# A change to a kernel

A Trainium2 kernel in raw Bass. Each change is traced through the code before it is run; then its result is given, and at the end why.

## The inputs

From the reference program:

~~~python
kernel_name = 'mk_adaln_d1_jaxref_r4_0504c2'
~~~

The reference program's inputs, by name, type and shape:

~~~text
L0_attn_x: float32 [2, 2048, 256]
L0_attn_w_attn: float32 [256, 2056]
L0_attn_w_proj: float32 [1024, 256]
L0_attn_ln_w: float32 [64]
L0_ffn_Wr: float32 [8, 256]
L0_ffn_W1: float32 [8, 256, 1024]
L0_ffn_b1: float32 [8, 1024]
L0_ffn_W2: float32 [8, 1024, 256]
L0_ffn_b2: float32 [8, 256]
L0_ffn_fw1: float32 [256, 1024]
L0_ffn_fb1: float32 [1024]
L0_ffn_fw2: float32 [1024, 256]
L0_ffn_fb2: float32 [256]
L0_c: float32 [2, 256]
L0_wmod: float32 [256, 1536]
~~~

## The kernel

This version passes the check below. Parts that the changes do not touch are left out, as marked.

~~~python
from contextlib import ExitStack
import concourse.bass as bass
from concourse import mybir
from concourse.alu_op_type import AluOpType as ALU
F32 = mybir.dt.float32
F32R = mybir.dt.float32r
U32 = mybir.dt.uint32
I32 = mybir.dt.int32
ACT = mybir.ActivationFunctionType
AX = mybir.AxisListType
P = 128
B, T, D = 2, 2048, 256
NTOK = B * T
NT = T // P
NTT = NTOK // P
KD = D // P
HEADS, KVH, HD = 16, 8, 64
QW, KW = HEADS * HD, KVH * HD
QKV = QW + 2 * KW
PAIRS = B * KVH
TB = 512
NB = T // TB
ST = TB // P
E, INNER, CAP = 8, 1024, 1280
KI = INNER // P
GATE_BIAS = 6.906768
LN_EPS = 1e-5
CREDIT = 16
def ready(k):
    return k + (CREDIT + 1)
def free(k, depth):
    return k + (CREDIT + 1 - depth)
class Program:
    def __init__(self, nc, ctx, tag):
        self.nc, self.ctx, self.tag, self.sems = nc, ctx, tag, []
    def sbuf(self, name, shape, dt=F32):
        return self.ctx.enter_context(self.nc.sbuf_tensor(f"{self.tag}_sb_{name}", shape, dt))
    def psum(self, name, shape, dt=F32):
        return self.ctx.enter_context(self.nc.psum_tensor(f"{self.tag}_ps_{name}", shape, dt))
    def sem(self, name):
        self.sems.append(self.nc.alloc_semaphore(f"{self.tag}_{name}"))
        return self.sems[-1]
def apart(eng, keep):
    eng.sem_inc(keep.passed, 1)
class Chain:
    def __init__(self, eng, sem, base=0):
        self.eng, self.sem, self.base, self.n = eng, sem, base, 0
# ... lines 48 to 62 left out
def rows_memory(nc, ctx):
    rows = Keep()
    m = Program(nc, ctx, "rows")
    rows.silu = m.sbuf("silu", [P, B, KD, P])
    rows.w = m.sbuf("w", [P, KD, 6 * D])
    rows.w_in = m.sem("w_in")
# ... lines 69 to 113 left out
def project(nc, keep, early, x, q_rows, k_rows, v_cent, gate_logit):
    with ExitStack() as ctx:
# ... lines 116 to 162 left out
        def _(sp):
            for s in r_st + v_st + g_st:
                sp.sem_inc(s, 1)
            def rows(n, c):
                b, t = n // NT, n % NT
                dst, h0 = (k_rows, 0) if c == 0 else (q_rows, 8 * (c - 1))
                sp.wait_ge(rT_done, ready(n * 3 + c))
                apart(sp, keep)
                sp.dma_start(dst[b, h0:h0 + 8, :, bass.ds(t * P, P)].rearrange("(c hh) d t -> (hh d) c t", hh=2),
                             rT[:, c, :, :]).then_inc(r_st[c], 16)
# ... lines 173 to 192 left out
        def _(act):
# ... lines 194 to 198 left out
            def modulate(n, p):
# ... lines 200 to 203 left out
                for k in range(KD):
                    last = nc.scalar.activation(h[:, p, k, :], px[:, k, :], ACT.Identity,
                                                scale=keep.scale1[:, n // NT, k:k + 1], bias=keep.shift1[:, n // NT, k:k + 1])
# ... lines 207 to 353 left out
        def _(pe):
# ... lines 355 to 367 left out
            def chunk(n, p, c, first):
# ... lines 369 to 374 left out
                at = slice(cols[c], cols[c] + 512)
# ... lines 376 to 398 left out
            def turn(n, p, this, before, after):
                if this:
                    pe.wait_ge(h_done, ready(n))
                    pe.wait_ge(gate_out, free(n, 1))
                    for k in range(KD):
                        last = nc.tensor.matmul(pg[:, :], w[:, k, QKV:QKV + KVH], h[:, p, k, :], start=(k == 0), stop=(k == KD - 1))
                    last.then_inc(gate_mm, 1)
                    chunk(n, p, 0, not before)
                if before:
                    rotated(n - 1, 1 - p, 1)
                if this:
                    chunk(n, p, 1, not before)
                if before:
                    rotated(n - 1, 1 - p, 2)
                if this:
                    chunk(n, p, 2, not before)
                if after:
                    transpose_in(n + 1, 1 - p)
                if this:
                    chunk(n, p, 3, not before)
# ... lines 419 to 421 left out
def first_pair_memory(nc, ctx):
    first = Keep()
    m = Program(nc, ctx, "first")
    first.q = m.sbuf("q", [P, T])
    first.k = m.sbuf("k", [P, T])
    first.v = m.sbuf("v", [P, NT, HD])
    first.pair_in = m.sem("pair_in")
    return first
def load_pair(sp, b, j, q_rows, k_rows, v_cent, q_sb, k_sb, v_sb, pair_in):
    sp.dma_start(q_sb[:, :], q_rows[b, bass.ds(j * 2, 2), :, :].rearrange("h d t -> (h d) t")).then_inc(pair_in, 16)
    for half in range(2):
        sp.dma_start(k_sb[half * HD:(half + 1) * HD, :], k_rows[b, j, :, :]).then_inc(pair_in, 16)
    sp.dma_start(v_sb[:, :, :], v_cent[b, j, :, :, :]).then_inc(pair_in, 16)
def decays(nc, keep, first, rows, used_up, gate_logit, half_log, q_rows, k_rows, v_cent):
    CH = P // PAIRS
    CL = T // CH
    with ExitStack() as ctx:
        m = Program(nc, ctx, "dec")
# ... lines 440 to 450 left out
        row_mm, row_done = m.sem("row_mm"), m.sem("row")
# ... lines 452 to 455 left out
        def _(sp):
            sp.dma_start(g["x"][:, :], gate_logit.rearrange("b h (c t) -> (b h c) t", t=CL)).then_inc(x_in, 16)
            load_pair(sp, 0, 0, q_rows, k_rows, v_cent, first.q, first.k, first.v, first.pair_in)
            sp.wait_ge(sum_done, 1)
            sp.dma_start(half_log.rearrange("r (c t) -> (r c) t", t=CL), g["sc"][:, :]).then_inc(stored, 16)
# ... lines 461 to 465 left out
        def _(act):
            def copy_row(i):
                b, n = chunks[i]
                act.wait_ge(row_mm, i + 1)
                nc.scalar.activation(keep.mod[:, b, 2 * n:2 * n + 2, :], pr[i % RR][:, :].rearrange("p (s d) -> p s d", s=2),
                                     ACT.Copy).then_inc(row_done, 1)
            act.wait_ge(mag_done, 1)
            nc.scalar.activation(g["e"][:, :], g["mag"][:, :], ACT.Exp, scale=-1.0).then_inc(e_done, 1)
# ... lines 474 to 478 left out
            for i in range(CL // P):
                nc.scalar.activation(keep.neg_half[:, :, i::CL // P],
                                     pn[i][:, :].rearrange("p (r c) -> p r c", r=PAIRS), ACT.Copy, scale=-1.0)
# ... lines 482 to 501 left out
            nc.vector.tensor_copy(tot[:, :], g["mag"][:, CL - 1:CL]).then_inc(scan_done, 1)
            dve.wait_ge(carry_mm, 1)
            c.link(nc.vector.tensor_copy(tot[:, :], pt[:, :]))
            nc.vector.tensor_scalar(g["sc"][:, :], g["mag"][:, :], tot[:, :], None, ALU.add).then_inc(sum_done, 1)
        @block.tensor
        def _(pe):
            def row(i):
                b, n = chunks[i]
                if i >= RR:
                    pe.wait_ge(row_done, i - RR + 1)
                for k in range(KD):
                    last = nc.tensor.matmul(pr[i % RR][:, :], rows.silu[:, b, k, :], rows.w[:, k, n * RW:(n + 1) * RW],
                                            start=(k == 0), stop=(k == KD - 1))
                last.then_inc(row_mm, 1)
            pe.wait_ge(rows.w_in, 16)
            for i in range(RR):
                row(i)
            pe.wait_ge(scan_done, 1)
            nc.tensor.matmul(pt[:, :], keep.before[:, :], tot[:, :], start=True, stop=True).then_inc(carry_mm, 1)
            pe.wait_ge(sum_done, 1)
            for i in range(CL // P):
                last = nc.tensor.transpose(pn[i][:, :], g["sc"][:, i * P:(i + 1) * P], keep.ident[:, :])
# ... lines 524 to 602 stand in the diff
        k_sb = [first.k, m.sbuf("k1", [P, T])]
        v_sb = [first.v, m.sbuf("v1", [P, NT, HD])]
        hb = [m.sbuf(f"hb{i}", [P, T]) for i in range(2)]
        nh = m.sbuf("nh", [P, 2, NT])
# ... lines 607 to 887 stand in the diff
        w_raw = m.sbuf("w_raw", [P, KVH, D])
        w = m.sbuf("w", [P, KVH, D])
        basis_sb = m.sbuf("basis", [P, P])
        lnw = m.sbuf("lnw", [P, 1])
        wr = m.sbuf("wr", [P, KD, E])
        wr_raw = m.sbuf("wr_raw", [E, D])
        nT = m.sbuf("nT", [P, 2, KVH, P])
        xt = m.sbuf("xt", [P, 2, D])
        num = m.sbuf("num", [P, 2, HEADS, HD])
        sq = m.sbuf("sq", [P, HEADS, HD - 1])
        red = m.sbuf("red", [P, 5, HEADS])
        rinv = m.sbuf("rinv", [P, 2, HEADS])
        y = m.sbuf("y", [P, 2, HEADS, HD])
        yT = m.sbuf("yT", [P, 2, KVH, P])
        gx = m.sbuf("gx", [P, 2, D])
        st6 = m.sbuf("st6", [P, 6])
        mv = m.sbuf("mv", [P, 2, 2])
        rs = m.sbuf("rs", [P, 2, 2])
        xn = m.sbuf("xn", [P, 2, D])
        hs = m.sbuf("hs", [P, 2, D])
        h_st = m.sbuf("h_st", [P, 2, D])
        hT = m.sbuf("hT", [P, 2, KD, P])
        eps = m.sbuf("eps", [P, 1])
        pn = m.psum("pn", [P, HEADS, HD])
        py = m.psum("py", [P, KVH, P])
# ... lines 913 to 916 left out
        w_in, scaled, fold_mm, folded, wr_mm, wr_done, eps_done = (
            m.sem(s) for s in ("w_in", "scaled", "fold_mm", "folded", "wr_mm", "wr", "eps"))
# ... lines 919 to 921 left out
        n_mm, num_done, sq_done, var_done, std_done, r_done, y_done, y_mm, yT_done, a_mm = (
            m.sem(s) for s in ("n_mm", "num", "sq", "var", "std", "r", "y", "y_mm", "yT", "a_mm"))
        gx_done, x1_done, var2_done, std2_done, xn_done, hs_done, h2_done, h_mm, hT_done, l_mm, l_done, head_chain, norm_chain, mod_chain = (
            m.sem(s) for s in ("gx", "x1", "var2", "std2", "xn", "hs", "h2", "h_mm", "hT", "l_mm", "l", "head_chain", "norm_chain", "mod_chain"))
        ROW_OPS = 9
        x_t = x.rearrange("b (t p) d -> (b t) p d", p=P)
        num_t = num_rows.rearrange("(b j) p (t c) -> b t p j c", j=KVH, c=P)
        block = ctx.enter_context(nc.Block())
        def turns(eng, turn, fold=None):
# ... lines 931 to 935 left out
            with eng.Fori((LAST + 1) // 2, NTT // 2) as it:
# ... lines 937 to 941 left out
        def _(sp):
            for p in range(2):
                sp.sem_inc(h_out[p], 1)
                sp.sem_inc(n_in[p], 1)
                sp.sem_inc(x_in[p], 1)
# ... lines 947 to 953 left out
            def turn(n, p, there):
                if there[0]:
                    m_ = (n + 2) % NTT
                    sp.wait_ge(n_mm, ready(n))
                    apart(sp, keep)
                    sp.dma_start(nT[:, p, :, :], num_t[m_ // NT, m_ % NT]).then_inc(n_in[p], 16)
                if there[5]:
                    sp.wait_ge(h2_done, ready(n - 5))
                    apart(sp, keep)
                    sp.dma_start(h2_rows[n - 5], h_st[:, 1 - p, :]).then_inc(h_out[1 - p], 16)
                if there[4]:
                    sp.wait_ge(x1_done, ready(n - 4))
                    apart(sp, keep)
# ... lines 967 to 973 left out
        def _(act):
            for s in (sq_done, std_done, yT_done, std2_done, hT_done):
                act.sem_inc(s, CREDIT)
            act.wait_ge(eps_done, 1)
            def turn(n, p, there):
                if there[7]:
                    act.wait_ge(h_mm, ready(n - 7))
                    act.wait_ge(l_mm, free(n - 7, 2))
                    nc.scalar.activation(hT[:, 1 - p, :, :], ph[:, :, :], ACT.Copy).then_inc(hT_done, 1)
                if there[2]:
                    act.wait_ge(y_mm, ready(n - 2))
                    act.wait_ge(a_mm, free(n - 2, 2))
                    nc.scalar.activation(yT[:, p, :, :], py[:, :, :], ACT.Copy).then_inc(yT_done, 1)
                if there[0]:
                    act.wait_ge(num_done, ready(n))
                    act.wait_ge(var_done, free(n, 1))
                    nc.scalar.activation(sq[:, :, :], num[:, p, :, 0:HD - 1], ACT.Square).then_inc(sq_done, 1)
                if there[5]:
                    act.wait_ge(var2_done, ready(n - 5))
                    nc.scalar.activation(rs[:, 1 - p, 0:1], mv[:, 1 - p, 1:2], ACT.Sqrt, bias=eps[:, 0:1]).then_inc(std2_done, 1)
# ... lines 994 to 998 left out
        def _(pool):
            for s in (y_done, x1_done, hs_done, h2_done):
                pool.sem_inc(s, CREDIT)
            nc.gpsimd.memset(eps[:, 0:1], LN_EPS).then_inc(eps_done, 1)
            def turn(n, p, there):
                if there[4]:
# ... lines 1005 to 1007 left out
                    nc.gpsimd.tensor_tensor(keep.x1[:, n - 4, :], xt[:, p, :], gx[:, p, :], ALU.add).then_inc(x1_done, 1)
                if there[5]:
# ... lines 1010 to 1015 left out
                    pool.wait_ge(h_mm, free(n - 5, 2))
# ... lines 1017 to 1026 left out
        def _(dve):
# ... lines 1028 to 1053 left out
            def turn(n, p, there):
# ... lines 1055 to 1061 left out
                if there[0]:
                    b, t = n // NT, n % NT
                    row_max = keep.row_max[:, bass.ds(b * KVH, KVH), t, :]
# ... lines 1065 to 1151 left out
def choose(nc, keep, lanes, upto, total):
    SH = [P, NTT, E]
    FAR = float(1 << 20)
    with ExitStack() as ctx:
# ... lines 1156 to 1167 left out
        place = m.sbuf("place", SH)
# ... lines 1169 to 1173 left out
        x1_st, c_in, diff_done, exp_done, elig_done, count_mm, lost_done, lost_mm, chain = (
# ... lines 1175 to 1177 left out
        def _(sp):
            sp.dma_start(tri_raw[:, :], upto).then_inc(c_in, 16)
            sp.dma_start(keep.lanes[:, :], lanes).then_inc(c_in, 16)
            rows = total.rearrange("(n p) d -> p n d", p=P)
# ... lines 1182 to 1256 left out
def experts(nc, keep, w1, b1, w2, b2, token, spare, h2_rows, total):
    XT = CAP // P
# ... lines 1259 to 1264 left out
    CH = 4
# ... lines 1266 to 1268 left out
    with ExitStack() as ctx:
# ... lines 1270 to 1293 left out
        t_in, prep_done, hot_done, token_done, weight_done, turn_mm, list_mm, read_done, add_done, all_added, chain, sum_done = (
# ... lines 1295 to 1299 left out
        with ExitStack() as until_listed:
# ... lines 1301 to 1306 left out
            part = ml.sbuf("part", [P, 2, 2 * NTT])
# ... lines 1308 to 1343 left out
        def _(pool):
# ... lines 1345 to 1365 left out
            with pool.Fori(0, E // 2) as it:
                for G, p, g in both:
# ... lines 1368 to 1385 left out
                    for c in ((0, 1), (), (2, 3), ())[g] if g < 4 else ():
                        k, at = cuts[c]
# ... lines 1388 to 1395 left out
        def _(act):
# ... lines 1397 to 1400 left out
            def fetch(e, c):
                k, at = cuts[c]
# ... lines 1403 to 1409 left out
            def round_off(p, c, arrived):
                k, at = cuts[c]
# ... lines 1412 to 1420 left out
            with act.Fori(0, E // 2) as it:
                for G, p, g in both:
# ... lines 1423 to 1429 left out
                    for k in range(KI):
# ... lines 1431 to 1434 left out
                        nc.scalar.activation(h[:, k, :], p1[(G * KI + k) % RING][:, :], ACT.Gelu,
                                             bias=b1_cols[:, bass.ds(e * KI + k, 1)]).then_inc(up_done, 1)
# ... lines 1437 to 1439 left out
                    for t in range(g * GT, (g + 1) * GT):
                        act.wait_ge(y_done, free(e * XT + t, YR))
                        apart(act, keep)
                        nc.scalar.activation(gate[:, (p * XT + t) % YR, :], keep.mod[:, 1, 5, :], ACT.Copy,
                                             scale=weight[:, 1, bass.ds(e * XT + t, 1)]).then_inc(gate_done, 1)
# ... lines 1445 to 1449 left out
        def _(dve):
# ... lines 1451 to 1454 left out
            place = keep.place[:, :, :].rearrange("p n k -> p (n k)")
# ... lines 1456 to 1469 left out
            for b in range(B):
                with dve.Fori(0, TURNS // LR) as it:
                    for i in range(LR):
                        u = b * TURNS + it * LR + i
                        at = bass.ds(u * CH, CH)
# ... lines 1475 to 1630 left out
        st = m.sem("st")
# ... lines 1632 to 1735 left out
def build(nc, dr):
    with ExitStack() as ctx:
        keep = Keep()
        m = Program(nc, ctx, "keep")
        keep.weight = m.sbuf("weight", [P, NTT, 2])
        keep.place = m.sbuf("place", [P, NTT, 2])
        keep.lanes = m.sbuf("lanes", [P, P])
        keep.plain = m.sbuf("plain", [P, NTT])
        keep.flag = m.sbuf("flag", [P, 1], I32)
        keep.ident = m.sbuf("ident", [P, P])
        keep.before = m.sbuf("before", [P, P])
        keep.mod = m.sbuf("mod", [P, B, 6, D])
        keep.sign = m.sbuf("sign", [P, D])
        keep.shift1 = m.sbuf("shift1", [P, B, KD])
        keep.scale1 = m.sbuf("scale1", [P, B, KD])
        keep.neg_half = m.sbuf("neg_half", [P, PAIRS, NT])
        keep.row_max = m.sbuf("row_max", [P, PAIRS, NT, 2])
        keep.logits = m.sbuf("logits", [P, NTT, E])
        scratch = lambda name, shape: nc.dram_tensor(name, shape, F32, kind="Internal").ap()
        q_rows = scratch("q_rows", (B, HEADS, HD, T))
        k_rows = scratch("k_rows", (B, KVH, HD, T))
        v_cent = scratch("v_cent", (B, KVH, P, NT, HD))
        gate_logit = scratch("gate_logit", (B, KVH, T))
        half_log = scratch("half_log", (PAIRS, T))
        num_rows = scratch("num_rows", (PAIRS, P, T))
        keep.passed = m.sem("passed")
# ... lines 1762 to 1772 left out
        total = scratch("total", (NTOK + CAP, D))
# ... lines 1774 to 1791 left out
    scale = HD ** -0.5
# ... lines 1793 to 1796 left out
    before = ((r[:, None] // ch == r[None, :] // ch) & (r[:, None] < r[None, :])).astype(np.float32)
# ... lines 1798 to 1821 left out
~~~

## The check

Each version is built for the chip and then run in the instruction-level simulator with its race detector on. The run must end, and the outputs must be finite and agree with the reference within bounds. A version can fail by a data race, a semaphore race, a deadlock, NaN or inf, wrong values, a read of memory that it has not written, or a refusal by the build. The simulator fills memory that was never written with NaN and refuses most reads of bytes that still belong to an earlier tile. The race detector takes semaphore waits and drains, with what follows from them, as order. Queue order serves between TensorE's matmuls and transposes, except in the row-tile case below; on another engine it does not order a compute instruction's write after an earlier compute instruction's read, whatever the distance. It also counts as data races, when nothing orders them, two engines on one PSUM bank and 32-partition quadrant, reads included; two matmuls from different row tiles of one tiling mode into one bank and quadrant; and two Pool instructions in which different Q7 cores both read or both write the same 16 partitions, the cores being counted from each operand's start partition. A wait on an engine's compute instruction covers its earlier compute instructions. Most reads of SBUF or PSUM bytes last written under another tensor's name are refused, padding included.

## Change 1, to the kernel above

~~~diff
--- before.py
+++ after.py
@@ -524,79 +524,95 @@
             last.then_inc(turned, 1)
             for i in range(RR, len(chunks)):
                 row(i)
-LATE = (2, 1)
-LATE_AT = (3, 6)
-OWN_0_AT = (5, 7, 9, 11)
-OWN_3_AT = 2
-MAX_0_AT = 5
-MAX_3_AT = 1
-SQUARES = 8
+GUARD = 1e-15
 AHEAD = 3
-LAG = 4.5
-GUARD = 1e-15
-def attention_steps():
-    off = {i: [("off", i, s) for s in range(ST * i)] for i in range(1, NB)}
-    diag = {i: [("diag", i, j) for j in range(ST)] for i in range(NB)}
-    steps = []
-    for n, st in enumerate(off[3]):
-        if n in LATE_AT:
-            steps.append(("max", LATE[LATE_AT.index(n)], 0))
-        steps.append(st)
-        if n in OWN_0_AT:
-            steps.append(diag[0][OWN_0_AT.index(n)])
-    for n, st in enumerate(off[2]):
-        steps.append(st)
-        if OWN_3_AT <= n < OWN_3_AT + ST:
-            steps.append(diag[3][n - OWN_3_AT])
-        if n == MAX_0_AT:
-            steps.append(("max", 0, 0))
-    for n, st in enumerate(off[1]):
-        steps.append(st)
-        steps.append(diag[2][n])
-        if n == MAX_3_AT:
-            steps.append(("max", 3, 0))
-    return steps + diag[1]
+PATTERN = ("o1 d3 o1 d3 x0 o1 d3 o1 d3 "
+           "o2 o2 d1 o2 d1 o2 x3 o2 d1 o2 d1 o2 o2 "
+           "o3 d2 o3 d2 o3 x1 o3 d2 o3 d2 o3 o3 d0 o3 d0 x2 o3 o3 d0 o3 d0 o3")
+CARRIED = ("d3", "x3", "x0")
+def attention_places():
+    kinds, count, pattern = {"o": "off", "d": "diag", "x": "max"}, {}, []
+    for word in PATTERN.split():
+        s = count.get(word, 0)
+        count[word] = s + 1
+        pattern.append((word in CARRIED, kinds[word[0]], int(word[1]), s))
+    N = len(pattern)
+    place = {}
+    for body in range(PAIRS + 1):
+        for n, (carried, kind, i, s) in enumerate(pattern):
+            q = body - carried
+            if 0 <= q < PAIRS:
+                place[q, kind, i, s] = body * N + n
+    return N, place
+class Order:
+    def __init__(self, places):
+        self.ops = sorted(places, key=lambda op: (places[op], op))
+        self.rank = {op: k for k, op in enumerate(self.ops)}
+    def count(self, op):
+        return self.rank[op] + 1
+    def __iter__(self):
+        return iter(self.ops)
 def attend(nc, keep, first, q_rows, k_rows, v_cent, half_log, num_rows):
-    steps = attention_steps()
-    N = len(steps)
-    squares = [n for n in range(N) if steps[n][0] != "max"]
-    diags = [n for n in range(N) if steps[n][0] == "diag"]
-    maxes = [n for n in range(N) if steps[n][0] == "max"]
-    sq_of = {n: g for g, n in enumerate(squares)}
-    own_of = {n: d for d, n in enumerate(diags)}
-    m_of = {n: r for r, n in enumerate(maxes)}
-    NS, ND = len(squares), len(diags)
-    def due(n):
-        d = n + (AHEAD + 0.5 if steps[n][0] == "off" else LAG)
-        return min(d if int(d) % 2 else d + 1, N + AHEAD - 0.7)
-    use_order = sorted(squares, key=lambda n: (due(n), n))
-    use_of = {n: u for u, n in enumerate(use_order)}
-    done_order = (0, 3, 2, 1)
-    done_of = {i: d for d, i in enumerate(done_order)}
-    last_off = {i: n for n in range(N) for k, i, _ in [steps[n]] if k == "off"}
-    last_use = {i: n for n in use_order for k, i, _ in [steps[n]]}
-    after = {n: [] for n in range(N)}
-    at = {st: n for n, st in enumerate(steps)}
-    for j in range(ST):
-        after[at["off", 3, 1 + j]].append(("decay", 0, j))
-        after[at[("off", 3, 6 + 2 * j) if j < 3 else ("off", 2, 1)]].append(("decay", 3, j))
-        after[at["off", 2, 4 + j]].append(("decay", 2, j))
-        after[at[("off", 1, 1 + j) if j < 3 else ("diag", 2, 3)]].append(("decay", 1, j))
-    after[at["off", 1, 3]].append(("factors",))
-    A, R, SR = SQUARES, 3, 3
-    decay_base = {0: 0, 3: ST, 2: 2 * ST, 1: 3 * ST}
-    assert N % 2 == 0 and NS % A == 0 and list(decay_base) == list(done_order)
-    assert all(sq_of[n] < sq_of[k] for n, k in zip(diags, diags[1:]))
-    def et_slot(i, p):
-        return (NB - 1 - i + p) % 2
-    def slot(n):
-        return n % SR
-    def slot_before(n):
-        return (n - SR, 0) if n >= SR else (max(k for k in range(N) if slot(k) == slot(n)), 1)
-    def own_slot(i):
-        return done_of[i] % 2
-    def acc_slot(i, p):
-        return {3: (0, 0), 0: (1, 2), 2: (2, 1), 1: (1, 2)}[i][p]
+    N, place = attention_places()
+    OFFS, OWNS = (1, 2, 3), (3, 1, 2, 0)
+    A, SR = 8, 3
+    offs = [op for op in place if op[1] == "off"]
+    diags = [op for op in place if op[1] == "diag"]
+    maxes = [op for op in place if op[1] == "max"]
+    def last_off(q, i):
+        return (q, "off", i, ST * i - 1)
+    def last_own(q, i):
+        return (q, "diag", i, ST - 1)
+    def values_at(op):
+        d = place[op] + (2.5 if op[1] == "off" else 5.5)
+        return d if int(d) % 2 else d + 1
+    def max_at(op):
+        if op[1] == "off":
+            return place[op] + 1.8 if op[3] else place[op[:3] + (1,)] + 1.79
+        return place[op] + 4.8
+    blocks = [(q, i) for q in range(PAIRS) for i in OFFS]
+    owns = [(q, i) for q in range(PAIRS) for i in OWNS]
+    s_order = Order(place)
+    av_order = Order({op: values_at(op) for op in offs + diags})
+    sq_order = Order({op: place[op] + (0 if op[1] == "off" else 2.2) for op in offs + diags})
+    dec_order = Order({op: place[op] - 5 for op in diags})
+    et_order = Order({(q, i): place[q, "off", i, 0] + 0.5 for q, i in blocks})
+    max_order = Order({op: max_at(op) for op in offs + diags})
+    own_order = Order({op: place[op] + 0.3 for op in diags})
+    row_order = Order({op: place[op] + 0.6 for op in maxes})
+    scale_order = Order({(q, i): max_at(last_off(q, i)) + 0.01 for q, i in blocks})
+    part_order = Order({(q, i): values_at(last_off(q, i)) + 1.2 for q, i in blocks})
+    total_order = Order({(q, i): values_at(last_own(q, i)) + 1.2 for q, i in owns})
+    slots = Order({op: place[op] for op in offs + diags})
+    pe_todo = [(place[op], "s", op) for op in place] + [(values_at(op) + AHEAD, "av", op) for op in offs + diags]
+    act_todo = [(place[op] + (0 if op[1] == "off" else 2.2), "sq", op) for op in offs + diags]
+    act_todo += [(place[op] - 5, "dec", op) for op in diags]
+    act_todo += [(place[q, "off", i, 0] + 0.5, "et", (q, i)) for q, i in blocks]
+    act_todo += [(q * N + N * 0.85, "factors", (q + 1,)) for q in range(PAIRS - 1)]
+    dve_todo = [(max_at(op), "max", op) for op in offs + diags]
+    dve_todo += [(place[op] + 0.3, "own", op) for op in diags]
+    dve_todo += [(place[op] + 0.6, "row", op) for op in maxes]
+    dve_todo += [(max_at(last_off(q, i)) + 0.01, "scale", (q, i)) for q, i in blocks]
+    dve_todo += [(values_at(last_off(q, i)) + 1.2, "part", (q, i)) for q, i in blocks]
+    dve_todo += [(values_at(last_own(q, i)) + 1.2, "total", (q, i)) for q, i in owns]
+    pe_todo.sort(), act_todo.sort(), dve_todo.sort()
+    def slot(op):
+        return s_order.rank[op] % SR
+    def slot_user(op):
+        k = s_order.rank[op] - SR
+        return s_order.ops[k] if k >= 0 else None
+    def a_slot(op):
+        return slots.rank[op] % A
+    def a_user(op):
+        k = slots.rank[op] - A
+        return slots.ops[k] if k >= 0 else None
+    def block_before(order, op, n):
+        k = order.rank[op] - n
+        return order.ops[k] if k >= 0 else None
+    def key_of(op):
+        return op[3] if op[1] == "off" else op[2] * ST + op[3]
+    def left(op):
+        return 0 if op[1] == "off" else op[3] * P
     with ExitStack() as ctx:
         m = Program(nc, ctx, "att")
         q_sb = [first.q, m.sbuf("q1", [P, T])]
@@ -607,281 +623,214 @@
         f = m.sbuf("f", [P, 2, NB - 1, NT - ST])
         fg = m.sbuf("fg", [P, 2, NB - 1, NT - ST])
         neg2 = m.sbuf("neg2", [P, 2, NB])
-        guard = m.sbuf("guard", [P, 1])
         et = m.sbuf("et", [P, 2, TB])
         dec = m.sbuf("dec", [P, 2, ST, TB])
         a = m.sbuf("a", [P, A, 2, TB])
-        acc = m.sbuf("acc", [P, R, 2, TB])
+        acc = m.sbuf("acc", [P, NB, 2, TB])
         part = m.sbuf("part", [P, 2, TB])
         num = m.sbuf("num", [P, 2, TB])
         s_ps = [m.psum(f"s{i}", [P, 2, TB]) for i in range(SR)]
         off_ps = m.psum("off", [P, TB])
         own_ps = m.psum("own", [P, TB])
-        guard_done = m.sem("guard")
         pair_in = [first.pair_in, m.sem("pair_in1")]
         num_st = [m.sem(f"num_st{i}") for i in range(2)]
         prep_done, et_done, exp_done, dec_done = (m.sem(s) for s in ("prep", "et", "exp", "dec"))
-        LOADS = 16 * 5
         s_done, sq_done, own_done, av_done, max_done, row_done, num_done, scaled, part_done = (
             m.sem(s) for s in ("s", "sq", "own", "av", "max", "row", "num", "scaled", "part"))
+        LOADS = 16 * 5
         block = ctx.enter_context(nc.Block())
+        def wait(eng, sem, order, op):
+            if op is not None:
+                eng.wait_ge(sem, order.count(op))
+        def arrived(eng, q):
+            eng.wait_ge(pair_in[q % 2], LOADS * (q // 2 + 1))
         @block.sync
         def _(sp):
+            def load_logs(q):
+                sp.dma_start(hb[q % 2][:, :], half_log[q, None, :].to_broadcast([P, T])).then_inc(pair_in[q % 2], 16)
+            def load(q):
+                load_pair(sp, q // KVH, q % KVH, q_rows, k_rows, v_cent, q_sb[q % 2], k_sb[q % 2], v_sb[q % 2], pair_in[q % 2])
+                load_logs(q)
+            load_logs(0)
+            load(1)
+            for n, (q, i) in enumerate(total_order):
+                sp.wait_ge(num_done, n + 1)
+                sp.dma_start(num_rows[q, :, i * TB:(i + 1) * TB], num[:, n % 2, :]).then_inc(num_st[n % 2], 16)
+                if i == 3 and q + 2 < PAIRS:
+                    load(q + 2)
             for i in range(2):
-                sp.sem_inc(num_st[i], 1)
-            def load_logs(q, p):
-                sp.dma_start(hb[p][:, :], half_log[q, None, :].to_broadcast([P, T])).then_inc(pair_in[p], 16)
-            load_logs(0, 0)
-            with sp.Fori(0, PAIRS // 2) as it:
-                for p in range(2):
-                    q = it * 2 + p
-                    sp.wait_ge(av_done, ready(q * NS - 1))
-                    apart(sp, keep)
-                    after_it = (q + 1) % PAIRS
-                    load_pair(sp, after_it // KVH, after_it % KVH, q_rows, k_rows, v_cent, q_sb[1 - p], k_sb[1 - p], v_sb[1 - p], pair_in[1 - p])
-                    load_logs(after_it, 1 - p)
-                    for d, i in enumerate(done_order):
-                        sp.wait_ge(num_done, ready(q * NB + d))
-                        apart(sp, keep)
-                        sp.dma_start(num_rows[q, :, i * TB:(i + 1) * TB], num[:, d % 2, :]).then_inc(num_st[d % 2], 16)
-            for i in range(2):
-                sp.wait_ge(num_st[i], 1 + 16 * PAIRS * NB // 2)
+                sp.wait_ge(num_st[i], 16 * PAIRS * NB // 2)
         @block.gpsimd
         def _(pool):
-            for s in (dec_done,):
-                pool.sem_inc(s, CREDIT)
-            nc.gpsimd.memset(guard[:, :], GUARD).then_inc(guard_done, 1)
-            def mask(q, i, j):
-                pool.wait_ge(exp_done, ready(q * ND + decay_base[i] + j))
-                apart(pool, keep)
-                tile = dec[:, own_slot(i), j, 0:P]
+            for n, (q, _, i, j) in enumerate(dec_order):
+                pool.wait_ge(exp_done, n + 1)
+                tile = dec[:, OWNS.index(i) % 2, j, 0:P]
                 nc.gpsimd.affine_select(out=tile, in_=tile, compare_op=ALU.is_ge, fill=0.0, base=0,
                                         pattern=[[1, P]], channel_multiplier=-1).then_inc(dec_done, 1)
-            with pool.Fori(0, PAIRS // 2) as it:
-                for p in range(2):
-                    q = it * 2 + p
-                    for n in range(N):
-                        for what in after[n]:
-                            if what[0] == "decay":
-                                mask(q, *what[1:])
         @block.scalar
         def _(act):
-            for s in (prep_done, et_done, exp_done, sq_done):
-                act.sem_inc(s, CREDIT)
-            def factors(q, p):
-                k = q % PAIRS
-                nc.scalar.activation(nh[:, p, :], keep.neg_half[:, k, :], ACT.Copy).then_inc(prep_done, 1)
-                act.wait_ge(prep_done, ready(q * 3))
+            def factors(q):
+                p = q % 2
+                nc.scalar.activation(nh[:, p, :], keep.neg_half[:, q, :], ACT.Copy).then_inc(prep_done, 1)
+                act.wait_ge(prep_done, q * 3 + 1)
                 for i in range(1, NB):
                     last = nc.scalar.activation(f[:, p, i - 1, 0:ST * i], nh[:, p, 0:ST * i], ACT.Exp,
                                                 bias=hb[p][:, i * TB:i * TB + 1])
                 last.then_inc(prep_done, 1)
-                act.wait_ge(prep_done, ready(q * 3 + 1))
+                act.wait_ge(prep_done, q * 3 + 2)
                 for i in range(1, NB):
                     nc.scalar.activation(fg[:, p, i - 1, 0:ST * i], f[:, p, i - 1, 0:ST * i], ACT.Copy, scale=GUARD)
                 nc.scalar.activation(neg2[:, p, :], hb[p][:, 0::TB], ACT.Copy, scale=-2.0).then_inc(prep_done, 1)
-            def query_factor(q, p, i):
-                act.wait_ge(prep_done, ready(q * 3 + 2))
-                act.wait_ge(part_done, free(q * (NB - 1) + NB - 1 - i + 1, 2))
-                act.wait_ge(scaled, free(q * (NB - 1) + NB - 1 - i, 2))
-                nc.scalar.activation(et[:, et_slot(i, p), :], hb[p][:, i * TB:(i + 1) * TB], ACT.Exp, scale=2.0,
-                                     bias=neg2[:, p, i:i + 1]).then_inc(et_done, 1)
-            def decay(q, p, i, j):
-                d = decay_base[i]
-                if j == 0:
-                    act.wait_ge(own_done, ready(q * ND + d - ST - 1))
-                w = TB - j * P
-                nc.scalar.activation(dec[:, own_slot(i), j, 0:w], hb[p][:, i * TB + j * P:(i + 1) * TB], ACT.Exp,
+                act.wait_ge(prep_done, q * 3 + 3)
+            def query_factor(q, i):
+                n = et_order.rank[q, i]
+                wait(act, part_done, part_order, block_before(part_order, (q, i), 2))
+                wait(act, scaled, scale_order, block_before(scale_order, (q, i), 2))
+                nc.scalar.activation(et[:, n % 2, :], hb[q % 2][:, i * TB:(i + 1) * TB], ACT.Exp, scale=2.0,
+                                     bias=neg2[:, q % 2, i:i + 1]).then_inc(et_done, 1)
+            def decay(op):
+                q, _, i, j = op
+                p, w = q % 2, TB - j * P
+                wait(act, own_done, own_order, block_before(own_order, op, 2 * ST))
+                nc.scalar.activation(dec[:, OWNS.index(i) % 2, j, 0:w], hb[p][:, i * TB + j * P:(i + 1) * TB], ACT.Exp,
                                      bias=nh[:, p, i * ST + j:i * ST + j + 1]).then_inc(exp_done, 1)
-            act.wait_ge(guard_done, 1)
-            act.wait_ge(pair_in[0], LOADS)
-            factors(0, 0)
-            act.wait_ge(prep_done, ready(2))
-            with act.Fori(0, PAIRS // 2) as it:
-                for p in range(2):
-                    q = it * 2 + p
-                    for n in range(N):
-                        kind, i, s = steps[n]
-                        if kind != "max":
-                            g = sq_of[n]
-                            last = use_of[squares[(g - A) % NS]] + (q if g >= A else q - 1) * NS
-                            act.wait_ge(av_done, ready(last))
-                            act.wait_ge(max_done, ready(last))
-                            if kind == "off":
-                                act.wait_ge(s_done, ready(q * N + n))
-                                nc.scalar.activation(a[:, g % A, :, :], s_ps[slot(n)][:, :, :], ACT.Square,
-                                                     scale=f[:, p, i - 1, s:s + 1], bias=fg[:, p, i - 1, s:s + 1]).then_inc(sq_done, 1)
-                                if s == 0:
-                                    query_factor(q, p, i)
-                            else:
-                                act.wait_ge(own_done, ready(q * ND + own_of[n]))
-                                nc.scalar.activation(a[:, g % A, :, s * P:TB], a[:, g % A, :, s * P:TB], ACT.Square).then_inc(sq_done, 1)
-                        for what in after[n]:
-                            if what[0] == "decay":
-                                decay(q, p, *what[1:])
-                            elif what[0] == "factors":
-                                act.wait_ge(pair_in[1 - p], it * LOADS + LOADS * (1 + p))
-                                factors(q + 1, 1 - p)
-                                act.wait_ge(prep_done, ready((q + 1) * 3 + 2))
+            def square(op):
+                q, kind, i, s = op
+                p, x, c = q % 2, a[:, a_slot(op), :, :], left(op)
+                if kind == "off":
+                    wait(act, av_done, av_order, a_user(op))
+                    wait(act, max_done, max_order, a_user(op))
+                    act.wait_ge(s_done, s_order.count(op))
+                    nc.scalar.activation(x, s_ps[slot(op)][:, :, :], ACT.Square,
+                                         scale=f[:, p, i - 1, s:s + 1], bias=fg[:, p, i - 1, s:s + 1]).then_inc(sq_done, 1)
+                else:
+                    act.wait_ge(own_done, own_order.count(op))
+                    nc.scalar.activation(x[:, :, c:TB], x[:, :, c:TB], ACT.Square).then_inc(sq_done, 1)
+            arrived(act, 0)
+            factors(0)
+            for _, what, op in act_todo:
+                if what == "sq":
+                    square(op)
+                elif what == "dec":
+                    decay(op)
+                elif what == "et":
+                    query_factor(*op)
+                else:
+                    arrived(act, *op)
+                    factors(*op)
         @block.vector
         def _(dve):
-            for s in (own_done, max_done, row_done, num_done, scaled, part_done):
-                dve.sem_inc(s, CREDIT)
-            for i in range(R):
-                last = nc.vector.memset(acc[:, i, :, :], 0.0)
-            last.then_inc(part_done, 1)
-            dve.wait_ge(part_done, CREDIT + 1)
-            def maximum(q, p, n):
-                kind, i, s = steps[n]
-                g, u = sq_of[n], use_of[n]
-                x = acc[:, acc_slot(i, p), :, :]
-                c = s * P if kind == "diag" else 0
+            def maximum(op):
+                q, kind, i, s = op
+                x, y, c = acc[:, i, :, :], a[:, a_slot(op), :, :], left(op)
                 if kind == "off" and s == 0:
                     return
-                dve.wait_ge(sq_done, ready(q * NS + g))
+                dve.wait_ge(sq_done, sq_order.count(op))
                 if kind == "diag" and s == 0 and i == 0:
-                    nc.vector.tensor_copy(x, a[:, g % A, :, :]).then_inc(max_done, 1)
+                    nc.vector.tensor_copy(x, y).then_inc(max_done, 1)
                 elif kind == "off" and s == 1:
-                    first = sq_of[at["off", i, 0]]
-                    nc.vector.tensor_tensor(x, a[:, first % A, :, :], a[:, g % A, :, :], ALU.max).then_inc(max_done, 2)
+                    nc.vector.tensor_tensor(x, a[:, a_slot((q, "off", i, 0)), :, :], y, ALU.max).then_inc(max_done, 2)
                 else:
-                    before = max(use_of[k] for k in squares if steps[k][1] == i and use_of[k] < u)
-                    dve.wait_ge(max_done, ready(q * NS + before))
                     if kind == "diag" and s == 0:
-                        dve.wait_ge(scaled, ready(q * (NB - 1) + NB - 1 - i))
-                    nc.vector.tensor_tensor(x[:, :, c:TB], x[:, :, c:TB], a[:, g % A, :, c:TB], ALU.max).then_inc(max_done, 1)
-                if last_off.get(i) == n:
-                    dve.wait_ge(max_done, ready(q * NS + u))
-                    dve.wait_ge(et_done, ready(q * (NB - 1) + NB - 1 - i))
-                    nc.vector.tensor_tensor(x, x, et[:, et_slot(i, p), None, :].to_broadcast([P, 2, TB]), ALU.mult).then_inc(scaled, 1)
-            def own_scores(q, p, n):
-                kind, i, j = steps[n]
-                d, w = own_of[n], TB - j * P
-                dve.wait_ge(s_done, ready(q * N + n))
-                dve.wait_ge(dec_done, ready(q * ND + decay_base[i] + j))
-                g = sq_of[n]
-                free_at = ready(use_of[squares[(g - A) % NS]] + (q if g >= A else q - 1) * NS)
-                dve.wait_ge(av_done, free_at)
-                dve.wait_ge(max_done, free_at)
-                nc.vector.scalar_tensor_tensor(a[:, g % A, :, j * P:TB], s_ps[slot(n)][:, :, j * P:TB], GUARD,
-                                               dec[:, own_slot(i), j, None, 0:w].to_broadcast([P, 2, w]),
+                        dve.wait_ge(scaled, scale_order.count((q, i)))
+                    else:
+                        dve.wait_ge(max_done, max_order.count((q, kind, i, s - 1)))
+                    nc.vector.tensor_tensor(x[:, :, c:TB], x[:, :, c:TB], y[:, :, c:TB], ALU.max).then_inc(max_done, 1)
+            def scale(q, i):
+                x = acc[:, i, :, :]
+                dve.wait_ge(max_done, max_order.count(last_off(q, i)))
+                dve.wait_ge(et_done, et_order.count((q, i)))
+                nc.vector.tensor_tensor(x, x, et[:, et_order.rank[q, i] % 2, None, :].to_broadcast([P, 2, TB]), ALU.mult).then_inc(scaled, 1)
+            def own_scores(op):
+                _, _, i, j = op
+                w = TB - j * P
+                wait(dve, av_done, av_order, a_user(op))
+                wait(dve, max_done, max_order, a_user(op))
+                dve.wait_ge(s_done, s_order.count(op))
+                dve.wait_ge(dec_done, dec_order.count(op))
+                nc.vector.scalar_tensor_tensor(a[:, a_slot(op), :, j * P:TB], s_ps[slot(op)][:, :, j * P:TB], GUARD,
+                                               dec[:, OWNS.index(i) % 2, j, None, 0:w].to_broadcast([P, 2, w]),
                                                ALU.add, ALU.mult).then_inc(own_done, 1)
-            def before_own(q, p, i):
-                dve.wait_ge(av_done, ready(q * NS + use_of[last_off[i]]))
-                dve.wait_ge(et_done, ready(q * (NB - 1) + NB - 1 - i))
-                dve.wait_ge(num_done, ready((q * NB + done_of[i] - 2) if done_of[i] > 1 else (q - 1) * NB + 2))
-                nc.vector.tensor_tensor(part[:, et_slot(i, p), :], off_ps[:, :], et[:, et_slot(i, p), :], ALU.mult).then_inc(part_done, 1)
-            def total(q, p, i):
-                d = done_of[i]
-                dve.wait_ge(av_done, ready(q * NS + use_of[last_use[i]]))
-                dve.wait_ge(num_st[d % 2], (q * (NB // 2) + d // 2) * 16 + 1)
+            def before_own(q, i):
+                n = et_order.rank[q, i] % 2
+                dve.wait_ge(av_done, av_order.count(last_off(q, i)))
+                dve.wait_ge(et_done, et_order.count((q, i)))
+                nc.vector.tensor_tensor(part[:, n, :], off_ps[:, :], et[:, n, :], ALU.mult).then_inc(part_done, 1)
+            def total(q, i):
+                n = total_order.rank[q, i]
+                dve.wait_ge(av_done, av_order.count(last_own(q, i)))
+                dve.wait_ge(num_st[n % 2], n // 2 * 16)
                 if i == 0:
-                    nc.vector.tensor_copy(num[:, d % 2, :], own_ps[:, :]).then_inc(num_done, 1)
+                    nc.vector.tensor_copy(num[:, n % 2, :], own_ps[:, :]).then_inc(num_done, 1)
                 else:
-                    dve.wait_ge(part_done, ready(q * (NB - 1) + d))
-                    nc.vector.tensor_tensor(num[:, d % 2, :], part[:, et_slot(i, p), :], own_ps[:, :], ALU.add).then_inc(num_done, 1)
-            def rows(q, n, pair):
-                i = steps[n][1]
-                dve.wait_ge(s_done, ready(q * N + n))
-                apart(dve, keep)
-                nc.vector.tensor_reduce(keep.row_max[:, pair, i * ST:(i + 1) * ST, :].rearrange("p c h -> p h c"),
-                                        s_ps[slot(n)][:, :, :].rearrange("p h (c k) -> p h c k", k=P), AX.X, ALU.max).then_inc(row_done, 1)
-            todo = [(due(n), 0, n) for n in use_order]
-            todo += [(due(last_use[i]) + 0.1, 1, i) for i in range(NB)]
-            todo += [(due(last_off[i]) + 0.05, 4, i) for i in range(1, NB)]
-            todo += [(n + 0.6, 2, n) for n in maxes]
-            todo += [(n + 0.6, 5, n) for n in diags]
-            todo.sort()
-            with dve.Fori(0, PAIRS // 2) as it:
-                for p in range(2):
-                    q = it * 2 + p
-                    for _, what, x in todo:
-                        if what == 0:
-                            maximum(q, p, x)
-                        elif what == 1:
-                            total(q, p, x)
-                        elif what == 4:
-                            before_own(q, p, x)
-                        elif what == 5:
-                            own_scores(q, p, x)
-                        else:
-                            rows(q, x, (q + PAIRS - 1) % PAIRS if steps[x][1] in LATE else q)
-            for k, i in enumerate(LATE):
-                dve.wait_ge(s_done, ready(PAIRS * N + AHEAD + k))
-                nc.vector.tensor_reduce(keep.row_max[:, PAIRS - 1, i * ST:(i + 1) * ST, :].rearrange("p c h -> p h c"),
-                                        s_ps[k][:, :, :].rearrange("p h (c k) -> p h c k", k=P), AX.X, ALU.max).then_inc(row_done, 1)
+                    dve.wait_ge(part_done, part_order.count((q, i)))
+                    nc.vector.tensor_tensor(num[:, n % 2, :], part[:, et_order.rank[q, i] % 2, :], own_ps[:, :], ALU.add).then_inc(num_done, 1)
+            def rows(op):
+                q, _, i, _ = op
+                dve.wait_ge(s_done, s_order.count(op))
+                nc.vector.tensor_reduce(keep.row_max[:, q, i * ST:(i + 1) * ST, :].rearrange("p c h -> p h c"),
+                                        s_ps[slot(op)][:, :, :].rearrange("p h (c k) -> p h c k", k=P), AX.X, ALU.max).then_inc(row_done, 1)
+            for _, what, op in dve_todo:
+                if what == "max":
+                    maximum(op)
+                elif what == "own":
+                    own_scores(op)
+                elif what == "row":
+                    rows(op)
+                elif what == "scale":
+                    scale(*op)
+                elif what == "part":
+                    before_own(*op)
+                else:
+                    total(*op)
         @block.tensor
         def _(pe):
-            for s in (s_done, av_done):
-                pe.sem_inc(s, CREDIT)
-            def turn_maxima(s, ring):
-                for h in range(2):
-                    for c in range(ST):
-                        last = nc.tensor.transpose(s_ps[s][:, h, c * P:(c + 1) * P],
-                                                   acc[:, ring, h, c * P:(c + 1) * P], keep.ident[:, :])
-                last.then_inc(s_done, 1)
-            def scores(q, p, n, arrived=None):
-                kind, i, s = steps[n]
-                k, back = slot_before(n)
-                if steps[k][0] == "max":
-                    pe.wait_ge(row_done, ready((q - back) * NB + m_of[k]))
-                elif steps[k][0] == "diag":
-                    pe.wait_ge(own_done, ready((q - back) * ND + own_of[k]))
+            def wait_slot(user):
+                if user is None:
+                    return
+                if user[1] == "max":
+                    pe.wait_ge(row_done, row_order.count(user))
+                elif user[1] == "diag":
+                    pe.wait_ge(own_done, own_order.count(user))
                 else:
-                    pe.wait_ge(sq_done, ready((q - back) * NS + sq_of[k]))
+                    pe.wait_ge(sq_done, sq_order.count(user))
+            def scores(op):
+                q, kind, i, s = op
+                p = q % 2
+                wait_slot(slot_user(op))
                 if kind == "max":
-                    if i in LATE:
-                        pe.wait_ge(max_done, ready((q - 1) * NS + use_of[last_use[i]]))
-                        turn_maxima(slot(n), acc_slot(i, 1 - p))
-                    else:
-                        pe.wait_ge(max_done, ready(q * NS + use_of[last_use[i]]))
-                        turn_maxima(slot(n), acc_slot(i, p))
+                    pe.wait_ge(max_done, max_order.count(last_own(q, i)))
+                    for h in range(2):
+                        for c in range(ST):
+                            last = nc.tensor.transpose(s_ps[slot(op)][:, h, c * P:(c + 1) * P], acc[:, i, h, c * P:(c + 1) * P], keep.ident[:, :])
+                    last.then_inc(s_done, 1)
                     return
-                if n == 0:
-                    pe.wait_ge(pair_in[p], arrived)
-                key = s if kind == "off" else i * ST + s
-                c = 0 if kind == "off" else s * P
+                if kind == "off" and i == 1 and s == 0:
+                    arrived(pe, q)
+                key, c = key_of(op), left(op)
                 for h in range(2):
                     at_h = slice(h * HD, (h + 1) * HD)
-                    last = nc.tensor.matmul(s_ps[slot(n)][:, h, c:TB], k_sb[p][at_h, key * P:(key + 1) * P],
+                    last = nc.tensor.matmul(s_ps[slot(op)][:, h, c:TB], k_sb[p][at_h, key * P:(key + 1) * P],
                                             q_sb[p][at_h, i * TB + c:(i + 1) * TB], start=True, stop=True)
                 last.then_inc(s_done, 1)
-            def values(q, p, n):
-                kind, i, s = steps[n]
-                g = sq_of[n]
-                key = s if kind == "off" else i * ST + s
-                c = 0 if kind == "off" else s * P
-                if s == 0:
-                    if kind == "diag":
-                        pe.wait_ge(num_done, free(q * NB + done_of[i], 1))
-                    else:
-                        pe.wait_ge(part_done, free(q * (NB - 1) + done_of[i], 1))
-                pe.wait_ge(sq_done, ready(q * NS + g))
+            def values(op):
+                q, kind, i, s = op
+                c = left(op)
+                if s == 0 and kind == "off":
+                    wait(pe, part_done, part_order, block_before(part_order, (q, i), 1))
+                if s == 0 and kind == "diag":
+                    wait(pe, num_done, total_order, block_before(total_order, (q, i), 1))
+                pe.wait_ge(sq_done, sq_order.count(op))
                 ps = off_ps if kind == "off" else own_ps
                 for h in range(2):
-                    last = nc.tensor.matmul(ps[h * HD:(h + 1) * HD, c:TB], v_sb[p][:, key, :], a[:, g % A, h, c:TB],
+                    last = nc.tensor.matmul(ps[h * HD:(h + 1) * HD, c:TB], v_sb[q % 2][:, key_of(op), :], a[:, a_slot(op), h, c:TB],
                                             start=(s == 0), stop=(s == (ST * i if kind == "off" else ST) - 1))
                 last.then_inc(av_done, 1)
-            todo = [(n, 0, n) for n in range(AHEAD, N)] + [(N + n, 1, n) for n in range(AHEAD)]
-            todo += [(due(n), 2, n) for n in use_order]
-            todo.sort()
-            assert todo[0][1] == 0 or todo[0][0] > AHEAD - 1
-            for n in range(AHEAD):
-                scores(0, 0, n, LOADS)
-            pe.wait_ge(part_done, CREDIT + 1)
-            with pe.Fori(0, PAIRS // 2) as it:
-                for p in range(2):
-                    q = it * 2 + p
-                    for _, what, n in todo:
-                        if what == 0:
-                            scores(q, p, n)
-                        elif what == 1:
-                            scores(q + 1, 1 - p, n, it * LOADS + LOADS * (1 + p))
-                        else:
-                            values(q, p, n)
-            pe.wait_ge(max_done, ready(PAIRS * NS - 1))
-            for k, i in enumerate(LATE):
-                turn_maxima(k, acc_slot(i, 1))
+            for _, what, op in pe_todo:
+                if what == "s":
+                    scores(op)
+                else:
+                    values(op)
 def close_attention(nc, keep, x, w_proj, ln_w, w_router, basis, num_rows, h2_rows):
     with ExitStack() as ctx:
         m = Program(nc, ctx, "close")
~~~

### Trace

1. Inventory, in diff order.
 - Hunk 1: `attention_steps` gives way to `PATTERN`, `attention_places`, `Order` and the sorted lists `pe_todo`, `act_todo`, `dve_todo`. Slot functions are ranks mod `SR`=3 and `A`=8.
 - Hunk 2 buffers: `guard` and its semaphore go, and `acc` grows from 3 to 4 blocks (+4 KiB per partition).
 - SP: unrolled loads and stores; the 1-credit on `num_st` goes.
 - Pool: unrolled masks, plain counts. ACT: factors, decays, squares and query factors from one list.
 - DVE: maxima, own scores, rows, scale, part and total from one list; the memset of `acc` goes.
 - PE: scores, transposes and values from one list; credits go.

2. Pattern positions, counted by hand.
 - Line one: o1.0=0, d3.0=1, o1.1=2, d3.1=3, x0=4, o1.2=5, d3.2=6, o1.3=7, d3.3=8.
 - Line two: o2 at 9, 10, 12, 14, 16, 18, 20, 21; d1 at 11, 13, 17, 19; x3=15.
 - Line three: o3 at 22, 24, 26, 28, 30, 32, 33, 35, 38, 39, 41, 43; d2 at 23, 25, 29, 31; x1=27; d0 at 34, 36, 40, 42; x2=37.
 - N=44: 24 off, 16 diag, 4 max. d3, x3 and x0 of pair q stand in body q+1, so x0 of pair 0 has place 48.

3. Space and banks. Attention tiles: six of 8 KiB for q, k and hb; v 8; a 32; acc 16; dec 16; et, part and num 4 each, near 132 KiB, well under about 208 before `keep`. PSUM: three `s_ps` of two banks plus `off` and `own`, exactly 8. In `scores`, row tile h always writes bank h of the slot, so two row tiles never meet in one bank.

4. Loads. Is pair 0 still being read when `load(2)` starts? It follows `num_done` for (0,3), whose `total` waits on `av_done` of d3.3. PE got there after all pair-0 scores, and that value waited on `sq_done`, which comes after the pair's ACT reads of `hb`. The chain closes through `dve.wait_ge(av_done, av_order.count(last_own(q, i)))`. `pair_in` reaches 64+16=80=`LOADS` for pair 0, and each later load adds 80. `num_st` starts at 0, wait `n // 2 * 16`, and ends at 32·16=512, as the last wait asks.

5. `acc` without memset. Is it read before a write? For i=1..3 the first operation is the off s=1 `tensor_tensor` from two `a` tiles into `x`; for i=0 it is `tensor_copy`. The `acc` block is fully written each time. Its old reader is PE's transpose; the next pair's first max waits on `sq_done`, itself behind a later `s_done`. Example: x0 at 48 precedes the next d0.0 at 78. Ordered.

6. `max_done` counting. Off s=0 increments nothing and s=1 adds 2. Could a diag fall between them in `max_order`? That needs a diag at place(s=1)−3: places −1, 7 and 21 hold o3.11 of the previous body, o1.3 and o2.7. None is a diag, so the counts agree.

7. `a` reuse. Example: d0.0 at 34 has its slot's old user eight off/diag places back, d2.1 at 25. Value of d2.1: 25+5.5=30.5, made odd, 31.5; on PE that is 34.5. The waits on `av_done` and `max_done` order the write of `own_scores`.

8. PSUM accumulators. The d1 values fall at 17.5 to 25.5, d2 29.5 to 37.5, d0 39.5 to 47.5, d3 51.5 to 57.5: blocks never interleave in `own_ps`. o1 3.5 to 9.5, o2 11.5 to 23.5, o3 25.5 to 45.5 in `off_ps`. The first matmul of each block waits for the previous block's DVE read, so neither bank is shared at once.

9. In-order queues: can the lists wait on each other in a circle? PE runs values at `values_at(op) + AHEAD`, scores and transposes at their place. The transposes wait on `max_done`, so each needs checking.
 - x1 at 27 needs max of d1.3, at 19+4.8=23.8 on DVE. Parts or totals before it: part of o1 at 10.7, which needs the value on PE at 12.5. Fine.
 - x2 at 37 needs max of d2.3 at 35.8. DVE before it: total of d1 at 26.7 (PE value 28.5), part of o2 at 24.7 (PE 26.5), own of d0.0 at 34.3 (score 34, value 34.5). All precede 37 on PE. Fine.
 - x0 of pair 0 at 48 needs max of d0.3: 42+4.8=46.8 on DVE.

10. DVE just before 46.8. `part` of (0,3) is at `values_at(last_off(q, i)) + 1.2`. The last off is o3.11 at 43: 43+2.5=45.5, int 45 is odd so it stays, and part is at 46.7. So `before_own(0,3)` precedes `maximum(d0.3)` on DVE.

11. What does that part wait for? `dve.wait_ge(av_done, av_order.count(last_off(q, i)))`: the value of o3.11. On PE this sits at 45.5+3=48.5, behind x0 at 48. Before its transposes x0 has `pe.wait_ge(max_done, max_order.count(last_own(q, i)))`, the count of d0.3.

12. Can either count be met otherwise? `max_done` reaches the count of d0.3 only when that max executes, since each max is counted by its rank and the next entries, o1.0/o1.1 of pair 1, come at 47.79 and 47.8. `av_done` reaches the count of o3.11 only after that value; d0.2, tied at 45.5, ranks before it, also on PE at 48.5. Both engines take their streams in program order and a wait holds what follows. The circle is PE x0 → DVE max d0.3 → DVE part (0,3) → PE value o3.11 → PE x0. No timing breaks it.

13. x3 of pair 0 at 59 needs max of d3.3 at 52+4.8=56.8; total of d0 at 48.7 needs PE 50.5, part of (1,1) at 54.7 needs PE 56.5. That one would be fine; only x0 closes a circle.

14. Weighing. Buffers, counters and orders of access hold in the places traced. The circle at the end of pair 0 is certain on every schedule and comes before any output is complete. The forecast is a hang in the attention phase, with PE waiting on `max_done` and DVE on `av_done`.

Verdict before the run: it deadlocks (chance of passing: 3 in 100).

### Result

The version deadlocked.

~~~text
DeadlockException: Deadlock detected!
simulate(): machine quiescent with 52 timeline(s) still parked — deadlock:
  core 0 I-1656: parked on SemWait { wait: SyncWait { sync_type: semaphore, id: 122, ant_name: Some("att_num"), wait_mode: sem_ge_imm, wait_value: Some(3), wait_reg: None }, receive_overhead_ns: 0 }
  core 0 I-1886: parked on SemWait { wait: SyncWait { sync_type: semaphore, id: 114, ant_name: Some("att_exp"), wait_mode: sem_ge_imm, wait_value: Some(17), wait_reg: None }, receive_overhead_ns: 35 }
  core 0 I-2541: parked on SemWait { wait: SyncWait { sync_type: semaphore, id: 119, ant_name: Some("att_av"), wait_mode: sem_ge_imm, wait_value: Some(34), wait_reg: None }, receive_overhead_ns: 4 }
[cut]
~~~

## Trying a fix

Steps 10 to 12 found this circle. SP's `att_num` 3 is the d0 total; Pool's `att_exp` 17 follows ACT. `att_av` 34 counts d0.2, which ACT's square of pair 1's o1.2 needs; DVE's 35 is likely cut. `part` must follow d0.3's maximum, keeping `PATTERN`.

~~~diff
--- before.py
+++ after.py
@@ -582,5 +582,5 @@
     row_order = Order({op: place[op] + 0.6 for op in maxes})
     scale_order = Order({(q, i): max_at(last_off(q, i)) + 0.01 for q, i in blocks})
-    part_order = Order({(q, i): values_at(last_off(q, i)) + 1.2 for q, i in blocks})
+    part_order = Order({(q, i): values_at(last_off(q, i)) + 1.4 for q, i in blocks})
     total_order = Order({(q, i): values_at(last_own(q, i)) + 1.2 for q, i in owns})
     slots = Order({op: place[op] for op in offs + diags})
@@ -594,5 +594,5 @@
     dve_todo += [(place[op] + 0.6, "row", op) for op in maxes]
     dve_todo += [(max_at(last_off(q, i)) + 0.01, "scale", (q, i)) for q, i in blocks]
-    dve_todo += [(values_at(last_off(q, i)) + 1.2, "part", (q, i)) for q, i in blocks]
+    dve_todo += [(values_at(last_off(q, i)) + 1.4, "part", (q, i)) for q, i in blocks]
     dve_todo += [(values_at(last_own(q, i)) + 1.2, "total", (q, i)) for q, i in owns]
     pe_todo.sort(), act_todo.sort(), dve_todo.sort()
~~~

`part` of (0,3) moves from 46.7 to 46.9, behind the maximum at 46.8, so x0 at 48 can run before the value at 48.5. Other parts move to 10.9 and 24.9; totals stay clear of the transposes' maxima. Counts keep their order, the next off block's value at 50.5 still follows, and no buffer grows. The remaining risk is a race or wrong value that the deadlock hid. Chance of passing: 86 in 100.

The patched version passed the check.

The pass confirms that `part` after d0.3's maximum opens the circle; in the run no race or wrong value showed behind it. The patched version was not run on a chip. It cures the fault in the order itself, keeping `PATTERN` and `AHEAD`, and gives up an earlier place for `part` of (0,3), among others, in DVE's list. The try's "`part` must follow" is too strong: the values of d0.2 and o3.11 issued before x0 at 48 would also open the circle with `PATTERN` kept, and so would x0 placed after 48.5, at the price of changing `PATTERN`. No other printed place needs mending.

## Why change 1 failed

Each engine issues its list in order, so a wait is sound only if its producer does not stand behind work that needs what follows the wait. The earlier kernel keyed PE's values and DVE's follow-up by one `due(n)`, with `before_own` at `due(last_off[i]) + 0.05`, just after its value; the change added `AHEAD` to PE's key alone.

A chip would hang too (not run): the Trainium skill names unsatisfiable waits as a hang cause and has matmuls stay in program order.

The trace in hindsight. The forecast was right, and by the right cause: steps 10 to 12 decided it, and a recount gives the same numbers. The deadlock's printed waits fit a run that passes the x1 and x2 transposes of pair 0, as step 9 held. Step 13, on x3 in the next body, was not reached by that run; the patched version ran through it and ended. The trace named no second fault, and the patched run showed none.

To carry over. When per-engine instruction lists are sorted by separate keys, compare each wait's key with its producer's key on the other engine, and look for crossings that close a circle over two or more engines; here an offset such as `AHEAD` added to PE's key alone moved a value behind a transpose that needed a max queued on DVE behind the work waiting for that value.
